# Reordering the gathers, expert products, input transposes and normalisation within one pipelined turn of the mixture-of-experts stage

A Trainium2 kernel in raw Bass, reviewed for correctness before it was run.

## The reference

~~~python
import numpy as np
import jax
import jax.numpy as jnp
def _softmax(x, axis=-1):
    return jax.nn.softmax(x, axis=axis)
def _gelu(x):
    return jax.nn.gelu(x, approximate=True)
def _silu(x):
    return jax.nn.silu(x)
def _sigmoid(x):
    return jax.nn.sigmoid(x)
def _layernorm(x, axis=-1, eps=1e-05):
    m = jnp.mean(x, axis=axis, keepdims=True)
    v = jnp.var(x, axis=axis, keepdims=True)
    return (x - m) / jnp.sqrt(v + eps)
def _scatter_add(tgt, idx, src, axis=0):
    return tgt.at[idx].add(src)
def _segment_sum(src, seg, n):
    return jax.ops.segment_sum(src, seg, n)
kernel_name = 'mk_macaron_d2_jaxref_r8_ccd573'
def setup_inputs(seed: int=0):
    np.random.seed(seed)
    _w = jnp.asarray
    def _L0_attn_setup():
        import jax, jax.numpy as jnp
        import numpy as np
        import math
        D_MODEL = 128
        N_HEADS = 16
        LATENT = 32
        key = jax.random.key(seed)
        ks = jax.random.split(key, 9)
        B, T, C, L = (2, 256, D_MODEL, LATENT)
        s = 0.02
        return {'x': jax.random.normal(ks[0], (B, T, C), dtype=jnp.float32), 'Wq': jax.random.normal(ks[1], (C, C), dtype=jnp.float32) * s, 'bq': jnp.zeros((C,), dtype=jnp.float32), 'Wkd': jax.random.normal(ks[2], (C, 2 * L), dtype=jnp.float32) * s, 'bkd': jnp.zeros((2 * L,), dtype=jnp.float32), 'Wku': jax.random.normal(ks[3], (L, 2 * C), dtype=jnp.float32) * s, 'bku': jnp.zeros((2 * C,), dtype=jnp.float32), 'Wo': jax.random.normal(ks[4], (C, C), dtype=jnp.float32) * s, 'bo': jnp.zeros((C,), dtype=jnp.float32)}
    _L0_attn_in = _L0_attn_setup()
    def _L0_ffn_setup():
        import jax, jax.numpy as jnp
        import numpy as np
        DIM = 128
        HIDDEN = 384
        SCALE = 1.0 / 127.0
        def _dequant(w_int, dtype):
            return w_int.astype(dtype) * jnp.asarray(SCALE, dtype)
        key = jax.random.key(seed)
        k_x, k_g, k_u, k_d = jax.random.split(key, 4)
        x = jax.random.normal(k_x, (4, 256, DIM), dtype=jnp.float32)
        w_gate = jax.random.randint(k_g, (HIDDEN, DIM), -127, 128, dtype=jnp.int32)
        w_up = jax.random.randint(k_u, (HIDDEN, DIM), -127, 128, dtype=jnp.int32)
        w_down = jax.random.randint(k_d, (DIM, HIDDEN), -127, 128, dtype=jnp.int32)
        return {'x': x, 'w_gate': w_gate, 'w_up': w_up, 'w_down': w_down}
    _L0_ffn_in = _L0_ffn_setup()
    def _L1_attn_setup():
        import jax, jax.numpy as jnp
        import numpy as np
        HEADS = 16
        KERNEL_SIZE = 4
        STRIDE = 2
        DIM = 128
        key = jax.random.key(seed)
        k1, k2, k3, k4 = jax.random.split(key, 4)
        B, L, C = (4, 512, DIM)
        x = jax.random.normal(k1, (B, L, C), dtype=jnp.float32)
        w_qkv = jax.random.normal(k2, (C, 3 * C), dtype=jnp.float32) * C ** (-0.5)
        w_out = jax.random.normal(k3, (C, C), dtype=jnp.float32) * C ** (-0.5)
        b_out = jax.random.normal(k4, (C,), dtype=jnp.float32) * 0.01
        return {'x': x, 'w_qkv': w_qkv, 'w_out': w_out, 'b_out': b_out}
    _L1_attn_in = _L1_attn_setup()
    def _L1_ffn_setup():
        import jax, jax.numpy as jnp
        import numpy as np
        D_MODEL = 128
        D1, D2 = (32, 32)
        F1, F2 = (64, 64)
        E = 64
        TOP_K = 2
        def kmoe(x_flat, W_router, A, B, scale, bias, d_in1, d_in2, d_out1, d_out2, top_k):
            logits = x_flat @ W_router.T
            vals, idx = jax.lax.top_k(logits, top_k)
            probs = jax.nn.softmax(vals, axis=-1)
            xs = x_flat.reshape(-1, d_in1, d_in2)
            Ag = A[idx]
            Bg = B[idx]
            Y = jnp.einsum('nkoi,nij,nkpj->nkop', Ag, xs, Bg)
            out = jnp.einsum('nkop,nk->nop', Y, probs).reshape(-1, d_out1 * d_out2)
            return out * scale + bias
        key = jax.random.key(seed)
        ks = jax.random.split(key, 12)
        s = 0.02
        return {'x': jax.random.normal(ks[0], (4, 256, D_MODEL), dtype=jnp.float32), 'W_up': jax.random.normal(ks[1], (E, D1 * D2), dtype=jnp.float32) * s, 'A_up': jax.random.normal(ks[2], (E, F1, D1), dtype=jnp.float32) * s, 'B_up': jax.random.normal(ks[3], (E, F2, D2), dtype=jnp.float32) * s, 'scale_up': jnp.ones((1,), dtype=jnp.float32), 'bias_up': jnp.zeros((F1 * F2,), dtype=jnp.float32), 'W_down': jax.random.normal(ks[4], (E, F1 * F2), dtype=jnp.float32) * s, 'A_down': jax.random.normal(ks[5], (E, D1, F1), dtype=jnp.float32) * s, 'B_down': jax.random.normal(ks[6], (E, D2, F2), dtype=jnp.float32) * s, 'scale_down': jnp.ones((1,), dtype=jnp.float32), 'bias_down': jnp.zeros((D1 * D2,), dtype=jnp.float32)}
    _L1_ffn_in = _L1_ffn_setup()
    _d = {'L0_attn_x': _L0_attn_in['x'], 'L0_attn_Wq': _L0_attn_in['Wq'], 'L0_attn_bq': _L0_attn_in['bq'], 'L0_attn_Wkd': _L0_attn_in['Wkd'], 'L0_attn_bkd': _L0_attn_in['bkd'], 'L0_attn_Wku': _L0_attn_in['Wku'], 'L0_attn_bku': _L0_attn_in['bku'], 'L0_attn_Wo': _L0_attn_in['Wo'], 'L0_attn_bo': _L0_attn_in['bo'], 'L0_ffn_w_gate': _L0_ffn_in['w_gate'], 'L0_ffn_w_up': _L0_ffn_in['w_up'], 'L0_ffn_w_down': _L0_ffn_in['w_down'], 'L1_attn_w_qkv': _L1_attn_in['w_qkv'], 'L1_attn_w_out': _L1_attn_in['w_out'], 'L1_attn_b_out': _L1_attn_in['b_out'], 'L1_ffn_W_up': _L1_ffn_in['W_up'], 'L1_ffn_A_up': _L1_ffn_in['A_up'], 'L1_ffn_B_up': _L1_ffn_in['B_up'], 'L1_ffn_scale_up': _L1_ffn_in['scale_up'], 'L1_ffn_bias_up': _L1_ffn_in['bias_up'], 'L1_ffn_W_down': _L1_ffn_in['W_down'], 'L1_ffn_A_down': _L1_ffn_in['A_down'], 'L1_ffn_B_down': _L1_ffn_in['B_down'], 'L1_ffn_scale_down': _L1_ffn_in['scale_down'], 'L1_ffn_bias_down': _L1_ffn_in['bias_down']}
    _x0 = _d['L0_attn_x']
    _d['L0_attn_x'] = jax.random.normal(jax.random.fold_in(jax.random.key(seed), 1), (16, 512, 128), dtype=_x0.dtype)
    del _x0
    return _d
def reference(L0_attn_x, L0_attn_Wq, L0_attn_bq, L0_attn_Wkd, L0_attn_bkd, L0_attn_Wku, L0_attn_bku, L0_attn_Wo, L0_attn_bo, L0_ffn_w_gate, L0_ffn_w_up, L0_ffn_w_down, L1_attn_w_qkv, L1_attn_w_out, L1_attn_b_out, L1_ffn_W_up, L1_ffn_A_up, L1_ffn_B_up, L1_ffn_scale_up, L1_ffn_bias_up, L1_ffn_W_down, L1_ffn_A_down, L1_ffn_B_down, L1_ffn_scale_down, L1_ffn_bias_down):
    def _L0_attn_ref(x, Wq, bq, Wkd, bkd, Wku, bku, Wo, bo):
        import jax, jax.numpy as jnp
        import numpy as np
        import math
        D_MODEL = 128
        N_HEADS = 16
        LATENT = 32
        B, T, C = x.shape
        H = N_HEADS
        D = C // H
        L = LATENT
        q = (x @ Wq + bq).reshape(B, T, H, D)
        kv_latent = jax.nn.gelu(x @ Wkd + bkd, approximate=False)
        lat = kv_latent[..., :L] + kv_latent[..., L:]
        kv = lat @ Wku + bku
        k = kv[..., :C].reshape(B, T, H, D)
        v = kv[..., C:].reshape(B, T, H, D)
        scale = 1.0 / math.sqrt(D)
        attn = jnp.einsum('bqhd,bkhd->bhqk', q, k) * scale
        causal = jnp.tril(jnp.ones((T, T), dtype=bool))
        attn = jnp.where(causal, attn, -jnp.inf)
        attn = jax.nn.softmax(attn, axis=-1)
        out = jnp.einsum('bhqk,bkhd->bqhd', attn, v).reshape(B, T, C)
        return out @ Wo + bo
    def _L0_ffn_ref(x, w_gate, w_up, w_down):
        import jax, jax.numpy as jnp
        import numpy as np
        DIM = 128
        HIDDEN = 384
        SCALE = 1.0 / 127.0
        def _dequant(w_int, dtype):
            return w_int.astype(dtype) * jnp.asarray(SCALE, dtype)
        wg = _dequant(w_gate, x.dtype)
        wu = _dequant(w_up, x.dtype)
        wd = _dequant(w_down, x.dtype)
        gate = jnp.einsum('bsd,hd->bsh', x, wg)
        up = jnp.einsum('bsd,hd->bsh', x, wu)
        h = jax.nn.silu(gate) * up
        return jnp.einsum('bsh,dh->bsd', h, wd)
    def _L1_attn_ref(x, w_qkv, w_out, b_out):
        import jax, jax.numpy as jnp
        import numpy as np
        HEADS = 16
        KERNEL_SIZE = 4
        STRIDE = 2
        DIM = 128
        B, L, C = x.shape
        ks, stride, heads = (KERNEL_SIZE, STRIDE, HEADS)
        hd = C // heads
        scale = C ** (-0.5)
        W = (L - ks) // stride + 1
        idx = jnp.arange(W)[:, None] * stride + jnp.arange(ks)[None, :]
        xw = x[:, idx]
        qkv = xw @ w_qkv
        q, k, v = jnp.split(qkv, 3, axis=-1)
        q = q.reshape(B, W, ks, heads, hd)
        k = k.reshape(B, W, ks, heads, hd)
        v = v.reshape(B, W, ks, heads, hd)
        dots = jnp.einsum('bwqhd,bwkhd->bwhqk', q, k) * scale
        attn = jax.nn.softmax(dots, axis=-1)
        o = jnp.einsum('bwhqk,bwkhd->bwqhd', attn, v).reshape(B, W, ks, C)
        o = o @ w_out + b_out
        out = jnp.zeros_like(x).at[:, idx.reshape(-1)].add(o.reshape(B, W * ks, C))
        return out
    def _L1_ffn_ref(x, W_up, A_up, B_up, scale_up, bias_up, W_down, A_down, B_down, scale_down, bias_down):
        import jax, jax.numpy as jnp
        import numpy as np
        D_MODEL = 128
        D1, D2 = (32, 32)
        F1, F2 = (64, 64)
        E = 64
        TOP_K = 2
        def kmoe(x_flat, W_router, A, B, scale, bias, d_in1, d_in2, d_out1, d_out2, top_k):
            logits = x_flat @ W_router.T
            vals, idx = jax.lax.top_k(logits, top_k)
            probs = jax.nn.softmax(vals, axis=-1)
            xs = x_flat.reshape(-1, d_in1, d_in2)
            Ag = A[idx]
            Bg = B[idx]
            Y = jnp.einsum('nkoi,nij,nkpj->nkop', Ag, xs, Bg)
            out = jnp.einsum('nkop,nk->nop', Y, probs).reshape(-1, d_out1 * d_out2)
            return out * scale + bias
        orig_shape = x.shape
        x_flat = x.reshape(-1, D1 * D2)
        h = kmoe(x_flat, W_up, A_up, B_up, scale_up, bias_up, D1, D2, F1, F2, TOP_K)
        h = jax.nn.gelu(h, approximate=False)
        y = kmoe(h, W_down, A_down, B_down, scale_down, bias_down, F1, F2, D1, D2, TOP_K)
        return y.reshape(*orig_shape[:-1], D_MODEL)
    x = L0_attn_x
    x = x + 0.5 * _L0_ffn_ref(_layernorm(x, axis=-1), L0_ffn_w_gate, L0_ffn_w_up, L0_ffn_w_down)
    x = x + _L0_attn_ref(_layernorm(x, axis=-1), L0_attn_Wq, L0_attn_bq, L0_attn_Wkd, L0_attn_bkd, L0_attn_Wku, L0_attn_bku, L0_attn_Wo, L0_attn_bo)
    x = x + 0.5 * _L0_ffn_ref(_layernorm(x, axis=-1), L0_ffn_w_gate, L0_ffn_w_up, L0_ffn_w_down)
    x = x + 0.5 * _L1_ffn_ref(_layernorm(x, axis=-1), L1_ffn_W_up, L1_ffn_A_up, L1_ffn_B_up, L1_ffn_scale_up, L1_ffn_bias_up, L1_ffn_W_down, L1_ffn_A_down, L1_ffn_B_down, L1_ffn_scale_down, L1_ffn_bias_down)
    x = x + _L1_attn_ref(_layernorm(x, axis=-1), L1_attn_w_qkv, L1_attn_w_out, L1_attn_b_out)
    x = x + 0.5 * _L1_ffn_ref(_layernorm(x, axis=-1), L1_ffn_W_up, L1_ffn_A_up, L1_ffn_B_up, L1_ffn_scale_up, L1_ffn_bias_up, L1_ffn_W_down, L1_ffn_A_down, L1_ffn_B_down, L1_ffn_scale_down, L1_ffn_bias_down)
    return x
_drawn_inputs = setup_inputs
def setup_inputs(seed=0):
    import zlib
    import numpy as np
    out = dict(_drawn_inputs(seed))
    spreads = {'L0_attn_bq': (0.0, 2.0),
     'L0_attn_bkd': (0.0, 2.0),
     'L0_attn_bku': (0.0, 2.0),
     'L0_attn_bo': (0.0, 2.0),
     'L1_ffn_bias_up': (0.0, 2.0),
     'L1_ffn_bias_down': (0.0, 2.0)}
    factors = {'L0_attn_Wq': 26.382,
     'L0_attn_Wkd': 32.341,
     'L0_attn_Wku': 8.0,
     'L0_attn_Wo': 8.0,
     'L1_attn_w_qkv': 8.0,
     'L1_attn_w_out': 8.0,
     'L1_attn_b_out': 64.0,
     'L1_ffn_W_up': 64.0,
     'L1_ffn_A_up': 64.0,
     'L1_ffn_B_up': 64.0,
     'L1_ffn_W_down': 64.0,
     'L1_ffn_A_down': 64.0,
     'L1_ffn_B_down': 64.0}
    for name, (base, spread) in spreads.items():
        noise = np.random.default_rng([zlib.crc32(name.encode()), seed]).standard_normal(out[name].shape)
        drawn = base * np.exp(spread * noise) if base else spread * noise
        out[name] = jnp.asarray(drawn.astype(out[name].dtype))
    for name, factor in factors.items():
        out[name] = (out[name] * factor).astype(out[name].dtype)
    return out
~~~

## The kernel before

This version passed the check below.

Parts that the change does not touch are left out, as marked.

~~~python
from contextlib import ExitStack
import numpy as np
import concourse.bass as bass
from concourse import mybir
F32 = mybir.dt.float32
BF16 = mybir.dt.bfloat16
I32 = mybir.dt.int32
U32 = mybir.dt.uint32
ALU = mybir.AluOpType
ACT = mybir.ActivationFunctionType
AX = mybir.AxisListType
P = 128
D = 128
RUN = 64
TOK = P * RUN
CH = 4
NCH = RUN // CH
HID = 384
HB = HID // P
EPS = 1e-5
BATCH, SEQ, HEADS, HD = 16, 512, 16, 8
LAT = 32
class Stage:
# ... lines 24 to 31 left out
    def sb(self, name, shape, dt=F32):
        return self.stack.enter_context(self.nc.sbuf_tensor(f"{self.name}_{name}", shape, dt))
    def ps(self, name, shape, dt=F32):
        return self.stack.enter_context(self.nc.psum_tensor(f"{self.name}_{name}", shape, dt))
    def sem(self, name):
        self.sems.append(self.nc.alloc_semaphore(f"{self.name}_{name}"))
# ... lines 38 to 51 left out
def setup(nc, keep, a):
    with Stage(nc, "setup") as st:
        raw = {n: st.sb(f"raw_{n}", [P, HB * D], I32) for n in ("gate", "up", "down")}
        deq = {n: st.sb(f"deq_{n}", [P, HB, D]) for n in ("gate", "up", "down")}
        turned_ps = [st.ps(f"turned{n}", [P, HB, P]) for n in range(3)]
        loaded_x, loaded_w, zeroed, made = (st.sem(n) for n in ("loaded_x", "loaded_w", "zeroed", "made"))
# ... lines 58 to 65 left out
        def _(act):
            act.dma_start(raw["gate"][:, :].rearrange("p (h d) -> p h d", h=HB),
                          a["L0_ffn_w_gate"].rearrange("(h p) d -> p h d", p=P)).then_inc(loaded_w, 16)
            act.dma_start(raw["up"][:, :].rearrange("p (h d) -> p h d", h=HB),
                          a["L0_ffn_w_up"].rearrange("(h p) d -> p h d", p=P)).then_inc(loaded_w, 16)
            act.dma_start(raw["down"][:, :], a["L0_ffn_w_down"]).then_inc(loaded_w, 16)
# ... lines 72 to 84 left out
        def _(dve):
            dve.wait_ge(loaded_w, 48)
            for n in ("gate", "up", "down"):
                nc.vector.tensor_scalar(deq[n][:, :, :].rearrange("p h d -> p (h d)"), raw[n][:, :],
                                        1.0 / 127.0, None, ALU.mult).then_inc(dequantized, 1)
# ... lines 90 to 93 left out
        def _(pe):
            pe.wait_ge(made, 1)
            for n, w in enumerate(("gate", "up", "down")):
                pe.wait_ge(dequantized, n + 1)
                for h in range(HB):
# ... lines 99 to 134 left out
def ffn(nc, keep, name):
    x, ident = keep["x"], keep["ident"]
    with Stage(nc, name) as st:
# ... lines 138 to 142 left out
        gate_ps = [st.ps(f"gate{k}", [P, CH * P]) for k in range(HB)]
        up_ps = [st.ps(f"up{k}", [P, CH * P]) for k in range(HB)]
        xn_ready, turned, xnT_ready, gated = (st.sem(n) for n in ("xn_ready", "turned", "xnT_ready", "gated"))
        silu_ready, h_ready, down_ready, added = (st.sem(n) for n in ("silu_ready", "h_ready", "down_ready", "added"))
        block = st.block()
        @block.vector
        def _(dve):
            def norm(c, k, ring=True):
                if ring:
                    dve.wait_ge(turned, c - 1)
                for t in range(CH):
                    ins = normalize(nc, keep, xn[k][:, t, :], c * CH + t)
                ins.then_inc(xn_ready, 1)
            def hidden(c, k, ring=True):
                if ring:
# ... lines 158 to 162 left out
            def add(c):
                dve.wait_ge(down_ready, c + 1)
                xs = x[:, bass.ds(c * CH, CH), :]
                nc.vector.scalar_tensor_tensor(out=xs, in0=down_ps[:, :, :], scalar=0.5, in1=xs,
                                               op0=ALU.mult, op1=ALU.add).then_inc(added, 1)
            norm(0, 0, False)
            norm(1, 1, False)
            hidden(0, 0, False)
            norm(2, 0)
            hidden(1, 1, False)
            add(0)
            with dve.Fori(1, NCH // 2 - 1) as j:
                norm(2 * j + 1, 1)
                hidden(2 * j, 0)
                add(2 * j - 1)
                norm(2 * j + 2, 0)
                hidden(2 * j + 1, 1)
                add(2 * j)
            norm(NCH - 1, 1)
            hidden(NCH - 2, 0)
            add(NCH - 3)
# ... lines 184 to 188 left out
        def _(pe):
            def turn(c, k, ring=True):
                pe.wait_ge(xn_ready, c + 1)
                if ring:
                    pe.wait_ge(xnT_ready, c)
# ... lines 194 to 258 left out
NEG = -1e30
NPAIR = HEADS // 2
SLOTS = 6
Q_PART = (0, 0, 1, 1, 0, 2)
K_PART = (0, 1, 0, 1, 2, 0)
ROWS = 16 * SLOTS
NG = 4
NSTEP = BATCH * NG
NKB = SEQ // P
def mla_project(nc, keep, a, st0, name):
    x, ident = keep["x"], keep["ident"]
    xnT, q_dram, k_dram, v_dram = st0
    with Stage(nc, name + "t") as st:
        xn = [st.sb(f"xn{k}", [P, CH, D]) for k in range(2)]
        turn_ps = [st.ps(f"turn{k}", [P, CH, P]) for k in range(2)]
        xn_ready, turned, copied = (st.sem(n) for n in ("xn_ready", "turned", "copied"))
        xnT_runs = xnT[:, :].rearrange("d (p r) -> d p r", r=RUN)
        block = st.block()
        @block.vector
        def _(dve):
            def norm(c, k, ring=True):
                if ring:
                    dve.wait_ge(turned, c - 1)
                for t in range(CH):
                    ins = normalize(nc, keep, xn[k][:, t, :], c * CH + t)
                ins.then_inc(xn_ready, 1)
            norm(0, 0, False)
            norm(1, 1, False)
            with dve.Fori(1, NCH // 2) as j:
                norm(2 * j, 0)
                norm(2 * j + 1, 1)
        @block.tensor
        def _(pe):
            def turn(c, k, ring=True):
                pe.wait_ge(xn_ready, c + 1)
                if ring:
                    pe.wait_ge(copied, c - 1)
# ... lines 296 to 312 left out
    with Stage(nc, name + "p") as st:
# ... lines 314 to 330 left out
        NST = 2 * SLOTS * 16
# ... lines 332 to 449 left out
EXP_UNITS = [(2 * SEQ, [(0, 0, 0), (SEQ, 1, 0)]),
             (2 * SEQ, [(0, 0, 1), (384, 0, 3), (SEQ, 1, 1), (SEQ + 384, 1, 3)]),
             (SEQ, [(0, 0, 2), (256, 1, 2)])]
EXP_AT = [0, 2 * SEQ, 4 * SEQ]
PROBS = 5 * SEQ
PROB_AT = {(hp, kb): EXP_AT[u] + c for u, (_, ps) in enumerate(EXP_UNITS) for c, hp, kb in ps}
MAX_UNITS = [(h, 1, 3) for h in range(4)] + [(h, 1, 2) for h in range(4)] + [(0, 2, 1), (2, 2, 1), (0, 4, 0)]
NEX, NMX = 2 * len(EXP_UNITS), len(MAX_UNITS)
def mla_attend(nc, keep, a, st0, name):
    ident, identb = keep["ident"], keep["identb"]
    xnT, q_dram, k_dram, v_dram = st0
    with Stage(nc, name) as st:
        QS = [st.sb(f"QS{k}", [P, NPAIR, SEQ], BF16) for k in range(2)]
        KS = [st.sb(f"KS{k}", [P, HEADS, SEQ], BF16) for k in range(2)]
        KP = [st.sb(f"KP{k}", [P, 2, SEQ], BF16) for k in range(2)]
# ... lines 465 to 571 left out
        def _(dve):
# ... lines 573 to 578 left out
            LINKED = 2
            def maxima(i, k):
# ... lines 581 to 583 left out
                for u, (h, n, qb) in enumerate(MAX_UNITS):
                    dve.wait_ge(max_mm, m * NMX + u + 1)
                    N = (qb + 1) * P
# ... lines 587 to 673 left out
        def _(pe):
# ... lines 675 to 744 left out
            def turn_raw(i, k):
                if there(i, k - 1):
                    s = 8 * i + k - 1
                    pe.wait_ge(raw_ready, s + 1)
                    if there(i, k + 3):
                        pe.wait_ge(m_ready, s + 5)
                    elif k % 4 == 1 and there(i, k - 2):
                        pe.wait_ge(batch_done, 2 * i + (k - 2) // 4 + 1)
                    elif there(i, k - 2):
                        pe.wait_ge(tok_ready, s)
                    for b in range(NKB):
# ... lines 756 to 811 left out
def mla(nc, keep, a, name):
    with ExitStack() as ctx:
        xnT = ctx.enter_context(nc.sbuf_tensor(f"{name}_xnT", [P, TOK], F32))
        q_dram = nc.dram_tensor(f"{name}_q", [NPAIR, ROWS, TOK], BF16, kind="Internal").ap()
        k_dram = nc.dram_tensor(f"{name}_k", [NPAIR, ROWS, TOK], BF16, kind="Internal").ap()
        v_dram = nc.dram_tensor(f"{name}_v", [P, BATCH * NKB, D], F32, kind="Internal").ap()
# ... lines 818 to 821 left out
E = 64
TOKS = 8
NS = RUN // TOKS
UI, UO = 32, 64
TAB = UI * UO
HALF = P // 2
MOE_TABLES = ("A_up", "B_up", "A_down", "B_down")
def moe_tables(nc, keep, a, tab, name):
    ident = keep["ident"]
    with Stage(nc, name) as st:
        raw = [st.sb(f"raw{k}", [P, TAB]) for k in range(2)]
        rest = [st.sb(f"rest{k}", [P, TAB]) for k in range(2)]
        second = [st.sb(f"second{k}", [P, TAB], BF16) for k in range(2)]
        router_up, router_down = st.sb("router_up", [E, TOKS, P]), st.sb("router_down", [E, UI, 2, UO])
        bias_rows, bias_left = st.sb("bias_rows", [UO, 2, UO]), st.sb("bias_left", [P, 2, UO])
        turn_ps = [st.ps(f"turn{k}", [P, TOKS, E]) for k in range(2)]
        loaded, loaded_r = [st.sem(f"loaded{k}") for k in range(2)], st.sem("loaded_r")
        link_sem, split_done, turned, copied = st.sem("link"), st.sem("split_done"), st.sem("turned"), st.sem("copied")
# ... lines 840 to 842 left out
        def _(sp):
            sp.dma_start(router_up[:, :, :], a["L1_ffn_W_up"].rearrange("e (t d) -> e t d", t=TOKS)).then_inc(loaded_r, 16)
            for h in range(2):
                sp.dma_start(router_down[:, :, h, :], a["L1_ffn_W_down"].rearrange("e (h o p) -> e h o p", h=2, p=UO)[:, h])\
# ... lines 847 to 852 left out
        def _(act):
# ... lines 854 to 859 left out
            for n in range(6):
                act.wait_ge(turned, n + 1)
                if n == 0:
                    out, src = tab["router_upT"][:, :, :], turn_ps[0][:, :, :]
                elif n == 1:
                    out, src = bias_left[:, 0, :], turn_ps[1][:, 0, :]
                else:
                    out, src = tab["router_downT"][:, (n - 2) * TOKS:(n - 1) * TOKS, :], turn_ps[n % 2][:, :, :]
                nc.scalar.copy(out, src).then_inc(copied, 1)
            act.wait_ge(copied, 6)
        @block.tensor
        def _(pe):
            pe.wait_ge(loaded_r, 8 * 16)
            for t in range(TOKS):
                mm = nc.tensor.transpose(turn_ps[0][:, t, :], router_up[:, t, :], ident[0:E, 0:E])
            mm.then_inc(turned, 1)
            nc.tensor.transpose(turn_ps[1][:, 0, :], bias_rows[:, :, :].rearrange("o h p -> o (h p)"),
                                ident[0:UO, 0:UO]).then_inc(turned, 1)
            for n in range(4):
                pe.wait_ge(copied, n + 1)
                for t in range(TOKS):
                    mm = nc.tensor.transpose(turn_ps[n % 2][:, t, :], router_down[:, n * TOKS + t, :, :].rearrange("e h p -> e (h p)"),
                                             ident[0:E, 0:E])
                mm.then_inc(turned, 1)
# ... lines 884 to 933 left out
def moe(nc, keep, tab, name):
    x, ident, identb = keep["x"], keep["ident"], keep["identb"]
    with Stage(nc, name) as st:
        xn = st.sb("xn", [P, TOKS, D])
        xnT = st.sb("xnT", [P, TOKS, P])
        xsT = st.sb("xsT", [P, 32, 2, UI])
        Bu, Au = st.sb("Bu", [P, 32, UO]), st.sb("Au", [P, 32, UO])
# ... lines 941 to 958 left out
        misc = [st.ps(f"misc{k}", [P, 512]) for k in range(2)]
        names = ("xn_ready", "turned_x", "log_mm", "logits", "one_ready", "pow_in", "pow_done",
                 "probs_ready", "oh_turned", "spread_mm", "free0", "free1", "gat_mm",
                 "gat_read", "z_mm", "z_read", "h_mm", "h_ready", "hR_ready", "pe_passed", "dve_passed",
                 "xsT_ready", "y_mm", "y_read", "x_done", "link", "zeroed", "x_biased")
        S = {n: st.sem(n) for n in names}
# ... lines 965 to 977 left out
        def has(s, d):
            return not isinstance(s, int) or 0 <= s + d < NS
        def before(s, j, up):
            if not isinstance(s, int) or 0 < s < NS:
                return 2 * up * s - up + j
            return j if s == 0 else 2 * up * NS - 2 * up + j
        def uses(s, j):
            if isinstance(s, int) and s == -1:
# ... lines 986 to 994 left out
        def _(pe):
            def gather(s, j):
                if j < 16:
                    m, w, q = j // 8, "BA"[j // 4 % 2], j % 4
# ... lines 999 to 1023 left out
            def z_free(s, j):
                if j % 8 >= 2 or not isinstance(s, int) or s > 0:
                    pe.wait_ge(S["z_read"], before(s, j, 8) - 1)
            def up_right(s, m, u):
                if u == 0:
                    pe.wait_ge(S["gat_read"], before(s, 8 * m + 4, 16))
# ... lines 1030 to 1037 left out
                mm.then_inc(S["z_mm"], 1)
            def up_left(s, m, u):
                if u == 0:
                    pe.wait_ge(S["gat_read"], before(s, 8 * m + 8, 16))
# ... lines 1042 to 1068 left out
            def down_left(s, u):
# ... lines 1070 to 1076 left out
                    for h in range(2):
                        for m in range(2):
                            rows, g = slice(64 * h, 64 * h + 64), 2 * h + m
                            for k in range(2):
                                mm = nc.tensor.matmul(y_ps[32 * g:32 * g + 32, n, :], Ad[rows, m, n, k, :],
                                                      Bd[rows, m, n, k, :], start=(k == 0), stop=(k == 1))
                if u == 7:
                    mm.then_inc(S["y_mm"], 1)
            def router(s, down, t0, t1):
                use, steps = (0, UI) if down else (3, TOKS)
                if t0 == 0:
                    if down:
                        pe.wait_ge(S["hR_ready"], s)
                    else:
                        for b in range(2):
                            pe.wait_ge(S[f"free{b}"], uses(s, 2) + 1)
                    pe.wait_ge(S["free0"], uses(s, use))
                for t in range(t0, t1):
                    half = slice(64 * (t % 2), 64 * (t % 2) + 64)
                    if down:
                        lhs, rhs = tab["router_downT"][:, t, :], hR[:, t, :]
                    else:
                        lhs, rhs = tab["router_upT"][:, t, :], xnT[:, t, :]
                    mm = nc.tensor.matmul(misc[0][half, 0:P], lhs, rhs, start=(t < 2), stop=(t >= (UI if down else TOKS) - 2))
                if t1 == steps:
                    mm.then_inc(S["log_mm"], 1)
            def logits(s, down):
                n = uses(s, 0 if down else 3)
                pe.wait_ge(S["free0"], n + 1)
                pe.wait_ge(S["free1"], n)
                nc.tensor.matmul(misc[1][:, 0:E], lgT[:, :], tab["spread"][:, :], start=True, stop=True).then_inc(S["logits"], 1)
            def choices(s, down):
                pe.wait_ge(S["one_ready"], routing(s, down) + 1)
                pe.wait_ge(S["free0"], uses(s, 1 if down else 4))
                for k in range(2):
                    mm = nc.tensor.transpose(misc[0][:, :].bitcast(BF16)[:, k * P:(k + 1) * P], onehot[k][:, :], identb[:, :])
                mm.then_inc(S["oh_turned"], 1)
                pe.wait_ge(S["probs_ready"], routing(s, down) + 1)
                pe.wait_ge(S["free1"], uses(s, 1 if down else 4))
                if down:
                    mm = nc.tensor.matmul(misc[1][:, 0:P], tab["pick_half"][:, :], spreadp[:, :, :].rearrange("p k c -> p (k c)"),
                                          start=True, stop=True)
                else:
                    for k in range(2):
                        mm = nc.tensor.matmul(misc[1][:, 0:HALF], tab[f"pick{k}"][:, :], spreadp[:, k, :],
                                              start=(k == 0), stop=(k == 1))
                mm.then_inc(S["spread_mm"], 1)
            def turn_x(s):
                pe.wait_ge(S["xn_ready"], s + 2)
                for b in range(2):
                    if not (isinstance(s, int) and s == -1):
                        pe.wait_ge(S[f"free{b}"], uses(s, 2))
                    for t in range(4):
                        mm = nc.tensor.transpose(misc[b][:, t * P:(t + 1) * P], xn[:, 4 * b + t, :], ident[:, :])
                    mm.then_inc(S["turned_x"], 1)
            def turn(s, k):
                up, down, nxt = has(s, 0), has(s, -1), has(s, 1)
                if up:
                    for u in range(4):
                        up_right(s, 0, u)
                        gather(s, 4 + u)
                        if down and u == 1:
                            logits(s, True)
                elif down:
                    logits(s, True)
                if up:
                    for u in range(4):
                        up_left(s, 0, u)
                        gather(s, 8 + u)
                    for u in range(4):
                        up_right(s, 1, u)
                        gather(s, 12 + u)
                        if down and u == 1:
                            choices(s, True)
                elif down:
                    choices(s, True)
                if nxt:
                    turn_x(s)
                for u in range(4):
                    if up:
                        up_left(s, 1, u)
                    if down:
                        gather(s, 16 + u)
                if nxt:
                    router(s, False, 0, TOKS)
                for u in range(4):
                    if down:
                        down_right(s, 0, u, 1 - k)
                        gather(s, 20 + u)
                    if nxt and u == 0:
                        logits(s, False)
                for u in range(4):
                    if down:
                        down_right(s, 1, u, 1 - k)
                        gather(s, 24 + u)
                for u in range(4):
                    if down:
                        gather(s, 28 + u)
                    if nxt and u == 1:
                        choices(s, False)
                if up:
                    router(s + 1, True, 0, UI // 2)
                for u in range(8):
                    if down:
                        down_left(s, u)
                    if nxt and u % 2:
                        gather(s + 1, u // 2)
                    if up:
                        router(s + 1, True, UI // 2 + 2 * u, UI // 2 + 2 * u + 2)
            turns(pe, turn)
        @block.vector
        def _(dve):
            def norm(s):
                if not (isinstance(s, int) and s == -1):
                    dve.wait_ge(S["turned_x"], 2 * s + 2)
                    dve.wait_ge(S["xsT_ready"], 8 * s + 8)
                for t in range(TOKS):
                    ins = normalize(nc, keep, xn[:, t, :], s * TOKS + TOKS + t)
                ins.then_inc(S["xn_ready"], 1)
            def square(s, u):
                m, h, k = u // 4, u // 2 % 2, u % 2
                if u == 0:
                    dve.wait_ge(S["xn_ready"], s + 1)
                src, dst = 64 * h + 32 * m, 64 * h + 32 * k
                nc.vector.transpose(xsT[dst:dst + 32, :, k, :].rearrange("j n i -> j i n"),
                                    xn[src:src + 32, :, :].rearrange("n t (c j) -> n (t c) j", j=32))\
                  .then_inc(S["xsT_ready"], 1)
            def placed(s, j):
                dve.wait_ge(S["gat_mm"], before(s, j, 16) + 1)
                src = gat_ps[j % 2][:, :].rearrange("n (c j) -> n c j", j=32)
                if j < 16:
                    q, dst = j % 4, (Bu, Au)[j // 4 % 2]
                    out = dst[:, :, q * 16:q * 16 + 16].rearrange("j n c -> j c n")
                else:
                    t, m, q = (j - 16) // 8, (j - 16) // 4 % 2, j % 4
                    if j % 8 == 0 and not (isinstance(s, int) and s == 1):
                        dve.wait_ge(S["y_mm"], s - 1)
                    dst = (Bd, Ad)[t]
                    out = dst[:, m, :, q // 2, q % 2 * 16:q % 2 * 16 + 16].rearrange("j n c -> j c n")
                nc.vector.transpose(out, src).then_inc(S["gat_read"], 1)
            def weigh_up(s, m, u):
                dve.wait_ge(S["z_mm"], before(s, 4 * m + u, 8) + 1)
                if u == 0 and m == 0:
                    dve.wait_ge(S["free1"], uses(s - 1, 4) + 1)
                c = 32 * m + 8 * u
                nc.vector.tensor_tensor(Zu[:, 8 * u:8 * u + 8, :], z_ps[u % 2][:, :, :],
                                        probu[:, c:c + 8].unsqueeze(2).broadcast_to([P, 8, UO]), ALU.mult)\
                  .then_inc(S["z_read"], 1)
            def weigh_down(s, m, u):
                dve.wait_ge(S["z_mm"], before(s, 8 + 4 * m + u, 8) + 1)
                if m == 0 and u == 0:
                    dve.wait_ge(S["free1"], uses(s, 1) + 1)
                c = 32 * m + 8 * u
                nc.vector.tensor_tensor(Bd[:, m, 8 * u:8 * u + 8, :, :],
                                        z_ps[u % 2][:, :, :].rearrange("p n (k c) -> p n k c", k=2),
                                        probd[:, :, c:c + 8].rearrange("p k n -> p n k").unsqueeze(3)
                                        .broadcast_to([P, 8, 2, 32]), ALU.mult).then_inc(S["z_read"], 1)
            def route(s, down, part):
                r = routing(s, down)
                LINKS = 7
                def link(n, ins):
                    ins.then_inc(S["link"], 1)
                def linked(n):
                    dve.wait_ge(S["link"], r * LINKS + n)
                if part == 0:
                    dve.wait_ge(S["logits"], r + 1)
                    nc.vector.tensor_copy(lg[:, :], misc[1][:, 0:E]).then_inc(S["free1"], 1)
                    dve.wait_ge(S["free1"], uses(s, 0 if down else 3) + 1)
                    pass_waits(dve, S["dve_passed"])
                    link(1, nc.vector.max(out=top[:, :], in_=lg[:, :]))
                    linked(1)
                    nc.vector.tensor_tensor(gap[:, :], top[:, 1:2], top[:, 0:1], ALU.subtract).then_inc(S["pow_in"], 1)
                    link(2, nc.vector.max_index(out=topi[:, :], in_max=top[:, :], in_values=lg[:, :]))
                elif part == 1:
                    linked(2)
                    link(3, nc.vector.tensor_copy(chosen[:, :], topi[:, 0:2]))
                    dve.wait_ge(S["pow_done"], r + 1)
                    link(4, nc.vector.tensor_scalar(den[:, :], ratio[:, :], 1.0, None, ALU.add))
                elif part == 2:
                    if not (isinstance(s, int) and s == -1):
                        dve.wait_ge(S["oh_turned"], r)
                    linked(4)
                    for k in range(2):
                        ins = nc.vector.tensor_scalar(onehot[k][:, :], tab["expert_no"][:, :, :].rearrange("p a e -> p (a e)"),
                                                      chosen[:, k:k + 1], None, ALU.is_equal)
                    ins.then_inc(S["one_ready"], 1)
                    link(5, nc.vector.reciprocal(prob[:, 0:1], den[:, :]))
                else:
                    if not (isinstance(s, int) and s == -1):
                        dve.wait_ge(S["spread_mm"], r)
                    linked(5)
                    link(6, nc.vector.tensor_tensor(prob[:, 1:2], ratio[:, :], prob[:, 0:1], ALU.mult))
                    scale = tab["scale_down" if down else "scale_up"][:, 0:1]
                    link(7, nc.vector.tensor_scalar(spreadp[:, 0, :], tab["spread"][:, :], prob[:, 0:1], scale, ALU.mult, ALU.mult))
                    linked(7)
                    nc.vector.tensor_scalar(spreadp[:, 1, :], tab["spread"][:, :], prob[:, 1:2], scale, ALU.mult, ALU.mult)\
                      .then_inc(S["probs_ready"], 1)
            def turn_back(s):
                dve.wait_ge(S["y_mm"], s)
                nc.vector.transpose(ytok.rearrange("n (o p) -> n p o", p=32),
                                    y_ps[:, :, :].rearrange("o n p -> o p n")).then_inc(S["y_read"], 1)
            def add(s):
                dve.wait_ge(S["y_read"], s)
                dve.wait_ge(S["x_biased"], s)
                xs = x[:, bass.ds(s * TOKS - TOKS, TOKS), :].rearrange("p t d -> p (t d)")
                nc.vector.tensor_tensor(xs, xs, ytok, ALU.add).then_inc(S["x_done"], 1)
            def turn(s, k):
                up, down, nxt, ended = has(s, 0), has(s, -1), has(s, 1), has(s, -2)
                for u in range(4):
                    if up:
                        weigh_up(s, 0, u)
                        placed(s, 4 + u)
                    if ended and u == 1:
                        turn_back(s - 1)
                    if ended and u == 3:
                        add(s - 1)
                for u in range(4):
                    if up:
                        placed(s, 8 + u)
                    if down:
                        route(s, True, u)
                    if up:
                        square(s, 4 + u)
                if nxt:
                    norm(s)
                if up:
                    for u in range(4):
                        weigh_up(s, 1, u)
                        placed(s, 12 + u)
                if down:
                    for u in range(4):
                        placed(s, 16 + u)
                    for u in range(4):
                        weigh_down(s, 0, u)
                        placed(s, 20 + u)
                for u in range(4):
                    if down:
                        weigh_down(s, 1, u)
                        placed(s, 24 + u)
                    if nxt and u > 0:
                        route(s, False, u - 1)
                for u in range(4):
                    if down:
                        placed(s, 28 + u)
                    if nxt and u == 0:
                        route(s, False, 3)
                if nxt:
                    for u in range(4):
                        square(s + 1, u)
                        placed(s + 1, u)
            nc.vector.memset(xsT[:, :, :, :], 0.0).then_inc(S["zeroed"], 1)
            dve.wait_ge(S["zeroed"], 1)
            turns(dve, turn)
            turn_back(NS)
            add(NS)
            dve.wait_ge(S["x_done"], NS)
        @block.gpsimd
        def _(pool):
            def turn(s, k):
                if has(s, 0):
                    pool.wait_ge(S["xn_ready"], s + 1)
                    xs = x[:, bass.ds(s * TOKS, TOKS), :].rearrange("p t d -> p (t d)")
                    nc.gpsimd.tensor_tensor(xs, xs, tab["bias_down"][:, :], ALU.add).then_inc(S["x_biased"], 1)
                for down in (True, False):
                    if has(s, -1 if down else 1):
                        r = routing(s, down)
                        pool.wait_ge(S["pow_in"], r + 1)
                        nc.gpsimd.tensor_tensor(ratio[:, :], tab["euler"][:, :], gap[:, :], ALU.pow).then_inc(S["pow_done"], 1)
            turns(pool, turn)
        @block.scalar
        def _(act):
            def copy_logits(s, down):
                act.wait_ge(S["log_mm"], routing(s, down) + 1)
                if not (isinstance(s, int) and s == -1):
                    act.wait_ge(S["logits"], routing(s, down))
                nc.scalar.copy(lgT[:, :], misc[0][:, 0:P]).then_inc(S["free0"], 1)
            def copy_choices(s, down):
                r = routing(s, down)
                act.wait_ge(S["oh_turned"], r + 1)
                turned = misc[0][:, :].bitcast(BF16)[:, 0:2 * P]
                if down:
                    nc.scalar.copy(ohTd[:, :, :], turned.rearrange("e (k n) -> e k n", k=2)).then_inc(S["free0"], 1)
                else:
                    if has(s, 0):
                        act.wait_ge(S["gat_mm"], before(s, 16, 16))
                    for k in range(2):
                        ins = nc.scalar.copy(ohTu[:, :, :, k, :].rearrange("e m h n -> e h m n"),
                                             turned[:, k * P:(k + 1) * P].rearrange("e (h m n) -> e h m n", h=2, m=2))
                    ins.then_inc(S["free0"], 1)
                act.wait_ge(S["spread_mm"], r + 1)
                if down:
                    nc.scalar.copy(probd[:, :, :], misc[1][:, 0:P].rearrange("p (k c) -> p k c", k=2)).then_inc(S["free1"], 1)
                else:
                    if has(s, 0):
                        act.wait_ge(S["z_read"], before(s, 8, 8))
                    nc.scalar.copy(probu[:, :], misc[1][:, 0:HALF]).then_inc(S["free1"], 1)
# ... lines 1373 to 1394 left out
            def turn(s, k):
                up, down, nxt = has(s, 0), has(s, -1), has(s, 1)
                if down:
                    copy_logits(s, True)
                if up:
                    for u in range(4):
                        gelu(s, 0, u, k)
                if down:
                    copy_choices(s, True)
                if nxt:
                    copy_turned(s)
                if up:
                    for u in range(4):
                        gelu(s, 1, u, k)
                if nxt:
                    copy_logits(s, False)
                if up:
                    for_router(s, k)
                if nxt:
                    copy_choices(s, False)
            turns(act, turn)
WR = 8
WCH = RUN // WR
WKEYS = 6
WSCALE = D ** -0.5
def window(nc, keep, a, name):
    x, ident = keep["x"], keep["ident"]
    with Stage(nc, name) as st:
# ... lines 1423 to 1443 left out
        out_ps = st.ps("out", [P, WR, D])
        names = ("loaded", "zeroed", "masks", "xn_ready", "filled", "moved", "carried", "prod_ready", "reduced", "link",
                 "dif_ready", "exp_done", "masked", "weighed", "accumulated", "oT_moved", "projected", "biased",
                 "added")
        S = {n: st.sem(n) for n in names}
# ... lines 1449 to 1475 left out
        def _(pe):
# ... lines 1477 to 1481 left out
            def halo():
                pe.wait_ge(S["xn_ready"], 1)
                for t in range(4):
                    mm = nc.tensor.transpose(bank[0][:, t, :], xn[:, t, :], ident[:, :])
# ... lines 1486 to 1494 left out
            def turn_chunk(c):
                pe.wait_ge(S["xn_ready"], c + 2)
                for b in range(2):
                    into = take(c, b)
# ... lines 1499 to 1539 left out
        def _(act):
# ... lines 1541 to 1581 left out
            def turn(c, k):
# ... lines 1583 to 1586 left out
                if not isinstance(c, int) or c + 1 < WCH:
                    move_chunk(c + 1, 1 - k)
                elif c + 1 == WCH:
                    nc.scalar.copy(kk[1 - k][:, 4:6, :], k_end[:, :, :])
                    nc.scalar.copy(vv[1 - k][:, 4:6, :], v_end[:, :, :]).then_inc(S["moved"], 1)
# ... lines 1592 to 1618 left out
        def _(dve):
            def edges():
                for n, at in enumerate((0, 7)):
# ... lines 1622 to 1625 left out
                    dve.wait_ge(S["masks"], 3 * n + 3)
            def norm(c):
                if not (isinstance(c, int) and c == 0):
                    dve.wait_ge(S["filled"], fill(c - 1, 1) + 1)
                else:
                    dve.wait_ge(S["filled"], 1)
                for t in range(WR):
                    ins = normalize(nc, keep, xn[:, t, :], c * WR + t)
                ins.then_inc(S["xn_ready"], 1)
            def scores(c):
                t0, t1 = rows(c)
# ... lines 1637 to 1703 left out
            for t, r in enumerate((RUN - 2, RUN - 1, 0, 1)):
                ins = normalize(nc, keep, xn[:, t, :], r)
            ins.then_inc(S["xn_ready"], 1)
            dve.wait_ge(S["loaded"], 48)
            def turn(c, k):
                if not isinstance(c, int) or c + 1 < WCH:
                    norm(c + 1)
                if not isinstance(c, int) or c >= 0:
                    scores(c)
# ... lines 1713 to 1729 left out
def macaron(nc, a, out, stages=range(6)):
    def allocate(ctx, shapes):
        return {n: ctx.enter_context(nc.sbuf_tensor(n, shape, dt)) for n, (shape, dt) in shapes.items()}
    Stage.used = []
    with ExitStack() as ctx:
# ... lines 1735 to 1750 left out
        tab = allocate(ctx, {
            **{w: ([P, TAB], BF16) for w in MOE_TABLES}, **{w + "3": ([P, TAB], BF16) for w in MOE_TABLES},
            "router_upT": ([P, TOKS, E], F32), "router_downT": ([P, UI, E], F32), "bias_up": ([P, 2, UO], BF16),
            "both": ([P, P], BF16),
            "bias_down": ([P, TOKS * D], F32), "scale_up": ([P, 1], F32), "scale_down": ([P, 1], F32),
            "expert_no": ([P, 2, E], F32), "spread": ([P, HALF], F32), "pick_half": ([P, P], F32),
            "pick0": ([P, P], F32), "pick1": ([P, P], F32), "euler": ([P, 1], F32)})
# ... lines 1758 to 1769 left out
_INS = ['L0_attn_x', 'L0_attn_Wq', 'L0_attn_bq', 'L0_attn_Wkd', 'L0_attn_bkd', 'L0_attn_Wku', 'L0_attn_bku',
# ... lines 1771 to 1774 left out
def kernel(**inputs):
# ... lines 1776 to 1779 left out
    for name in _INS:
        v = np.ascontiguousarray(inputs[name])
        arrays[f"in_{name}"] = v
        args[name] = nc.dram_tensor(f"in_{name}", v.shape, mybir.dt.from_np(v.dtype), kind="ExternalInput").ap()
    out = nc.dram_tensor("out_x", (BATCH, SEQ, D), F32, kind="ExternalOutput").ap()
# ... lines 1785 to 1788 left out
~~~

## The change

Each turn of `moe` overlaps the up-projection of one step with the down-projection of the previous step and the routing of the next. The change issues each gather ahead of the expert product beside it on the tensor engine, and makes the vector engine place gathered tables before it weighs products, so neither engine idles on the other. `norm` is split into four pieces that fill the gaps between the `placed(s, 16 + u)` calls, and `turn_x`, `router` and `logits` move later to match. Arithmetic and buffers are unchanged.

~~~diff
--- before.py
+++ after.py
@@ -1130,46 +1130,43 @@
                         mm = nc.tensor.transpose(misc[b][:, t * P:(t + 1) * P], xn[:, 4 * b + t, :], ident[:, :])
                     mm.then_inc(S["turned_x"], 1)
             def turn(s, k):
                 up, down, nxt = has(s, 0), has(s, -1), has(s, 1)
+                for u in range(4):
+                    if up:
+                        gather(s, 4 + u)
+                        up_right(s, 0, u)
+                    if down and u == 1:
+                        logits(s, True)
                 if up:
                     for u in range(4):
-                        up_right(s, 0, u)
-                        gather(s, 4 + u)
-                        if down and u == 1:
-                            logits(s, True)
-                elif down:
-                    logits(s, True)
-                if up:
-                    for u in range(4):
+                        gather(s, 8 + u)
                         up_left(s, 0, u)
-                        gather(s, 8 + u)
-                    for u in range(4):
+                for u in range(4):
+                    if up:
+                        gather(s, 12 + u)
                         up_right(s, 1, u)
-                        gather(s, 12 + u)
-                        if down and u == 1:
-                            choices(s, True)
-                elif down:
-                    choices(s, True)
+                    if down and u == 1:
+                        choices(s, True)
+                for u in range(4):
+                    if down:
+                        gather(s, 16 + u)
+                    if up:
+                        up_left(s, 1, u)
                 if nxt:
                     turn_x(s)
                 for u in range(4):
-                    if up:
-                        up_left(s, 1, u)
                     if down:
-                        gather(s, 16 + u)
-                if nxt:
-                    router(s, False, 0, TOKS)
-                for u in range(4):
-                    if down:
+                        gather(s, 20 + u)
                         down_right(s, 0, u, 1 - k)
-                        gather(s, 20 + u)
-                    if nxt and u == 0:
+                    if nxt and u == 1:
+                        router(s, False, 0, TOKS)
+                    if nxt and u == 2:
                         logits(s, False)
-                for u in range(4):
-                    if down:
+                if down:
+                    for u in range(4):
+                        gather(s, 24 + u)
                         down_right(s, 1, u, 1 - k)
-                        gather(s, 24 + u)
                 for u in range(4):
                     if down:
                         gather(s, 28 + u)
                     if nxt and u == 1:
@@ -1178,22 +1175,23 @@
                     router(s + 1, True, 0, UI // 2)
                 for u in range(8):
                     if down:
                         down_left(s, u)
-                    if nxt and u % 2:
+                    if nxt and u % 2 == 0:
                         gather(s + 1, u // 2)
                     if up:
                         router(s + 1, True, UI // 2 + 2 * u, UI // 2 + 2 * u + 2)
             turns(pe, turn)
         @block.vector
         def _(dve):
-            def norm(s):
-                if not (isinstance(s, int) and s == -1):
+            def norm(s, u):
+                if u == 0 and not (isinstance(s, int) and s == -1):
                     dve.wait_ge(S["turned_x"], 2 * s + 2)
                     dve.wait_ge(S["xsT_ready"], 8 * s + 8)
-                for t in range(TOKS):
+                for t in range(2 * u, 2 * u + 2):
                     ins = normalize(nc, keep, xn[:, t, :], s * TOKS + TOKS + t)
-                ins.then_inc(S["xn_ready"], 1)
+                if u == 3:
+                    ins.then_inc(S["xn_ready"], 1)
             def square(s, u):
                 m, h, k = u // 4, u // 2 % 2, u % 2
                 if u == 0:
                     dve.wait_ge(S["xn_ready"], s + 1)
@@ -1283,37 +1281,37 @@
             def turn(s, k):
                 up, down, nxt, ended = has(s, 0), has(s, -1), has(s, 1), has(s, -2)
                 for u in range(4):
                     if up:
+                        placed(s, 4 + u)
                         weigh_up(s, 0, u)
-                        placed(s, 4 + u)
                     if ended and u == 1:
                         turn_back(s - 1)
                     if ended and u == 3:
                         add(s - 1)
                 for u in range(4):
                     if up:
                         placed(s, 8 + u)
+                        square(s, 4 + u)
                     if down:
                         route(s, True, u)
-                    if up:
-                        square(s, 4 + u)
-                if nxt:
-                    norm(s)
                 if up:
                     for u in range(4):
+                        placed(s, 12 + u)
                         weigh_up(s, 1, u)
-                        placed(s, 12 + u)
+                for u in range(4):
+                    if down:
+                        placed(s, 16 + u)
+                    if nxt:
+                        norm(s, u)
                 if down:
                     for u in range(4):
-                        placed(s, 16 + u)
-                    for u in range(4):
+                        placed(s, 20 + u)
                         weigh_down(s, 0, u)
-                        placed(s, 20 + u)
                 for u in range(4):
                     if down:
+                        placed(s, 24 + u)
                         weigh_down(s, 1, u)
-                        placed(s, 24 + u)
                     if nxt and u > 0:
                         route(s, False, u - 1)
                 for u in range(4):
                     if down:
~~~

## The check

The check is the build for the chip, then a run in the instruction-level simulator with its race detector on. The run must end, and the outputs must be finite and agree with the reference within bounds. The ways it can end:

A. it passes
B. a data race: two accesses to the same memory (SBUF, PSUM or DRAM) that nothing orders, a PSUM bank conflict among them
C. a semaphore race: a wait that different increments can meet, or an increment or clear that is not ordered with a wait and can change what the wait sees
D. deadlock or hang: instructions wait on each other for ever, whether the build finds the cycle, the simulator stops, or the run times out
E. NaN or inf turns up in an output or on the way
F. wrong values: finite, but they differ from the reference by more than the check allows
G. a read of memory that was never written or still holds another tile's data, or an access out of bounds
H. the build refuses the kernel: no space, an operand or instruction that the hardware rules do not allow, or a check of the builder such as low-precision accumulation
I. the chip stops the program with an error

## The review, before the run

**Gather ring.** Gathers keep the order 4..31, then 0..3 of the next step, on both PE and DVE. `before(s, j, 16)` therefore still counts correctly. `gat_ps[j % 2]` stays a ring of two, and each `placed` waits for its own `gat_mm`. Safe.

**Au.** `placed(s, 4)` now runs before `weigh_up(s, 0, 0)`, so that wait no longer protects the previous readers. The wait on `gat_mm` does: gather 4 follows `up_left(s - 1, 1, 3)` on PE, and matmuls complete in order. Likewise `gather(s, 12)` follows `up_left(s, 0, 3)`. Safe.

**Bu and xsT.** `placed(s, 8)` and `square(s, 4)` still follow `weigh_up(s, 0, 3)`, whose `z_mm` wait covers all of `up_right(s, 0, *)`. `placed(s + 1, 0)` follows `weigh_up(s, 1, 3)`. Safe.

**Bd and Ad.** `placed` still waits for `y_mm` at j = 16 and 24. Each weighing waits for its own product. Safe.

**z ring.** Products keep their order, and DVE places gather 4+u before weighing u, matching PE's gather then product. No cycle.

**misc banks.** The order remains down logits, down choices, `turn_x`, `router(False)`, `logits(False)`, `choices(False)`. The `uses` indices still fit.

**norm.** The four calls cover t = 0..7 and increment `xn_ready` once, at u == 3. The waits sit at u == 0. Because `norm(s, 3)` now follows `placed(s, 19)`, `turn_x` must follow gather 19 on PE, and it does.

**Edges.** In turn -1 only the `nxt` parts run; in turn NS only the `down` parts and, on the vector engine, the `ended` parts run. The moved conditions preserve both.

**Least trusted place: `turn_x` against the scalar engine's order.** PE previously ran `choices(s, True)`, `turn_x(s)`, then `up_left(s, 1, u)`. It now runs all four `up_left(s, 1, u)` first and `turn_x(s)` afterwards. The scalar block is untouched:

`if nxt: copy_turned(s)` comes before `for u in range(4): gelu(s, 1, u, k)`.

So ACT cannot start any `gelu(s, 1, u)` until `copy_turned(s)` has seen `turned_x` from `turn_x(s)`. The question is whether PE can finish four `up_left(s, 1, u)` without a gelu of the same half. That depends on how many banks hold the up product.

- One u covers 8 tokens in each of two 64-row halves. The result is [128, 8, 64] fp32, which is 2 KiB per partition, or one bank. A half needs four such results.
- `gat_ps` takes 2 banks of 512 fp32, `z_ps` 2, `misc` 2, and `y_ps` ([128, 32, 32] fp32) 2. That is all eight banks that the Trainium skill's PSUM page gives.
- The up product must therefore share banks. `y_ps` is the natural host, being free between `turn_back` and `down_left`. It gives a ring of two.

The body of `up_left` is not shown, but with two banks u = 2 must wait until `gelu(s, 1, 0)` has read the bank. No other reader could free it, since the visible DVE code never reads h.

Turn 0 has `up` and `nxt` both true:

- PE issues `up_left(0, 1, 0)` and `(0, 1, 1)` into banks freed by `gelu(0, 0, 2)` and `(0, 0, 3)`, then stops at `up_left(0, 1, 2)` for `gelu(0, 1, 0)`.
- ACT has finished `gelu(0, 0, *)` and sits in `copy_turned(0)`. `turned_x` is 2 from turn -1 and must go beyond 2.
- `turn_x(0)` is behind `up_left(0, 1, 3)` on PE.

This is a closed cycle between PE and ACT. DVE finishes `norm(0, *)` and then waits in `route(0, False, 0)` for `logits`, which PE never reaches. The old order had no cycle because `turn_x` came before the second half. The matching fix is to move `copy_turned(s)` after the `gelu(s, 1, u)` loop.

A pass would need four free banks for h, and the visible tensors leave no room. Values and numerics are otherwise unaffected.

Chances: A 7%, B 2%, C 1%, D 87%, E 0.5%, F 1%, G 0.5%, H 0.5%, I 0.5%.

Forecast: D

## The result

The version deadlocked.

~~~text
DeadlockException: Deadlock detected!
simulate(): machine quiescent with 51 timeline(s) still parked — deadlock:
  core 0 I-14562: parked on SemWait { wait: SyncWait { sync_type: semaphore, id: 123, ant_name: Some("moe0_logits"), wait_mode: sem_ge_imm, wait_value: Some(2), wait_reg: None }, receive_overhead_ns: 7 }
  core 0 I-14564: parked on DeviceAcquire { device: Engine { engine: DVE, component: WAIT_STAGE }, role: OTHER, parts: DeviceParts { mask: 65535, mode: 0 } }
  core 0 I-16027: parked on SemWait { wait: SyncWait { sync_type: semaphore, id: 130, ant_name: Some("moe0_pow_in"), wait_mode: sem_ge_imm, wait_value: Some(2), wait_reg: None }, receive_overhead_ns: 35 }
  core 0 I-16029: parked on DeviceAcquire { device: Engine { engine: Pool, component: WAIT_STAGE }, role: OTHER, parts: DeviceParts { mask: 65535, mode: 0 } }
  core 0 I-16031: parked on DeviceAcquire { device: Engine { engine: Pool, component: WAIT_STAGE }, role: OTHER, parts: DeviceParts { mask: 65535, mode: 0 } }
  core 0 I-16033: parked on DeviceAcquire { device: Engine { engine: Pool, component: WAIT_STAGE }, role: OTHER, parts: DeviceParts { mask: 65535, mode: 0 } }
  core 0 I-16035: parked on DeviceAcquire { device: Engine { engine: Pool, component: WAIT_STAGE }, role: OTHER, parts: DeviceParts { mask: 65535, mode: 0 } }
  core 0 I-16123: parked on SemWait { wait: SyncWait { sync_type: semaphore, id: 101, ant_name: Some("moe0_turned_x"), wait_mode: sem_ge_imm, wait_value: Some(3), wait_reg: None }, receive_overhead_ns: 8 }
  core 0 I-16125: parked on DeviceAcquire { device: Engine { engine: Activation, component: WAIT_STAGE }, role: OTHER, parts: DeviceParts { mask: 65535, mode: 0 } }
  core 0 I-16127: parked on DeviceAcquire { device: Engine { engine: Activation, component: WAIT_STAGE }, role: OTHER, parts: DeviceParts { mask: 65535, mode: 0 } }
  core 0 I-16129: parked on DeviceAcquire { device: Engine { engine: Activation, component: WAIT_STAGE }, role: OTHER, parts: DeviceParts { mask: 65535, mode: 0 } }
  core 0 I-16131: parked on DeviceAcquire { device: Engine { engine: Activation, component: WAIT_STAGE }, role: OTHER, parts: DeviceParts { mask: 65535, mode: 0 } }
  core 0 I-16133: parked on DeviceAcquire { device: Engine { engine: Activation, component: WAIT_STAGE }, role: OTHER, parts: DeviceParts { mask: 65535, mode: 0 } }
  core 0 I-16135: parked on DeviceAcquire { device: Engine { engine: Activation, component: WAIT_STAGE }, role: OTHER, parts: DeviceParts { mask: 65535, mode: 0 } }
[cut]
~~~

## The repair

A later version passed the same check. Against the failing version:

~~~diff
--- before.py
+++ after.py
@@ -1393,24 +1393,23 @@
             def turn(s, k):
                 up, down, nxt = has(s, 0), has(s, -1), has(s, 1)
                 if down:
                     copy_logits(s, True)
                 if up:
                     for u in range(4):
                         gelu(s, 0, u, k)
                 if down:
                     copy_choices(s, True)
-                if nxt:
-                    copy_turned(s)
                 if up:
                     for u in range(4):
                         gelu(s, 1, u, k)
                 if nxt:
+                    copy_turned(s)
                     copy_logits(s, False)
                 if up:
                     for_router(s, k)
                 if nxt:
                     copy_choices(s, False)
             turns(act, turn)
 WR = 8
 WCH = RUN // WR
 WKEYS = 6
~~~

## Which parts matter

Each of these was run through the same check:

- only the part of the repair at lines 1402 to 1403 (from `if nxt:`) of the failing version: deadlocked, as before
- only the part of the repair at lines 1408 to 1408 (from `copy_logits(s, False)`) of the failing version: failed with a data race ("RaceCondition: Single-core race (core 0) / WRITE(moe0_xnT) without proper synchronization with prior op WRITE(moe0_xnT) which is Activation instruction #758, but this WRITE is only synchronized with Activation instructions through #757. / Prior Instruction I-16104 : ACT TensorCopy wait:S[moe0_turned_x]>=1 out=[dt.float32@moe0_xnT_set:[[1024, 128], [1, 512]]] in=[dt.float32@moe0_misc0_set:[[512, 128], [1, 512]]]  update:S[moe0_free0]++1")

## Why

The fault lies between two orders that stopped agreeing. The change moved `turn_x(s)` on the tensor engine (PE) behind all four `up_left(s, 1, u)`. The scalar engine's `turn` still ran `copy_turned(s)` ahead of the loop over `gelu(s, 1, u, k)`.

The code order on PE in a turn with `up` and `nxt` is `up_left(s, 1, 0..3)`, then `turn_x(s)`. On the scalar engine it is `gelu(s, 0, 0..3)`, `copy_turned(s)`, then `gelu(s, 1, 0..3)`.

Turn -1 has only `nxt`, so neither half exists, and its two transposed banks raise `turned_x` to 2. Turn 0 is the first with both. The three printed waits fit it:

- **Scalar engine:** `moe0_turned_x` with `wait_value: Some(3)` is the first wait of `copy_turned(0)`. The increment it needs is in `turn_x(0)`.
- **Vector engine:** `moe0_logits` with value 2 is `route(0, False, 0)`. By then it has issued `norm(0, 3)`, `placed(0, 15)` and `weigh_up(0, 1, 3)`. PE is therefore past `up_right(0, 1, 3)`.
- **Pool:** `moe0_pow_in` with value 2 comes from that same `route` call, so Pool only waits behind the vector engine.

PE thus stands between `up_right(0, 1, 3)` and the end of the first bank in `turn_x(0)`. The printed list is cut before any PE line, and, apart from the `gat_read` wait of `up_left` at u = 0, which `placed(0, 15)` meets, the waits inside `up_left` and `gelu` are left out. The repair fills the gap: in turn 0 it lets `gelu(0, 1, u)` run before `turned_x` reaches 3, and that frees PE. So an `up_left(0, 1, u)` waits, directly or through another semaphore, for a gelu of its own half. That gelu is behind `copy_turned(0)`, which waits for `turn_x(0)`, which is behind that `up_left`.

The repair is one move in two pieces: `copy_turned(s)` leaves its place before the second gelu loop and reappears just after it. The scalar engine then follows PE's order, and the whole version passed. It removes the cycle itself; it does not silence a check.

The runs of the parts show that neither piece stands alone.

- Removing the early call only still deadlocked. With no copy at all, nothing raises `free0` and `free1` for use 2, and `router(-1, False, 0, TOKS)` waits for `uses(s, 2) + 1`. That stop would come in turn -1; its parked waits are not printed.
- Adding the late call only leaves two calls. In turn -1 nothing lies between them, so a second copy writes `moe0_xnT` with no wait on the first. The reported race names a prior write with `wait:S[moe0_turned_x]>=1`, which is the first bank of turn -1. That run stops before it can say anything about the deadlock.

The rest of the change stayed in the passing version: the gather and product swaps, the split `norm`, and the moved `router`, `logits` and `gather(s + 1, u // 2)`. None of it is at fault alone. The split `norm` does bar the other obvious remedy. `norm(s, 3)` follows `placed(s, 19)`, so putting `turn_x(s)` back ahead of `gather(s, 19)` would make PE and the vector engine wait on each other once `down` is true (not run).

The evidence does not settle at which u PE stopped, on which semaphore, or which PSUM banks hold the up product.

## On a chip

It would hang a chip too: each engine follows its own program order, and no engine can reach the increment that another waits for, so the execute would run into its timeout. This rests on the order in the code, on the dependence of `up_left` on `gelu` inferred above, and on the Trainium skill's page "Debugging Trainium Hangs", which lists unsatisfiable semaphore waits as a cause of hangs; no chip run is shown.

## The review in hindsight

The review chose D and named the right cycle. The deciding step was to set PE's new order beside an engine that the change had not touched: "`if nxt: copy_turned(s)` comes before `for u in range(4): gelu(s, 1, u, k)`." It also placed the stop in turn 0, saw the vector engine waiting in `route(0, False, 0)`, and named the move that later passed.

One link rests on inference. The review held that the up product has "a ring of two" and that PE stops "at `up_left(0, 1, 2)`". It got there by sizing PSUM tensors whose declarations are mostly left out and by guessing `y_ps` as host. The outcome agrees with some dependence of `up_left` on `gelu` within the half, but no PE line is printed, so the ring depth and the value of u stay unconfirmed. The review did say that the body of `up_left` was not shown.

It did not follow the wait on to Pool, whose `pow_in` wait hangs on the same `route` call. That changes nothing in the verdict.

## What to carry to other kernels

When work is reordered on one in-order engine, write the new order beside the unchanged order of every engine that exchanges semaphores with it. If A now comes before B on one engine, look for an engine that takes the partner of B before the partner of A, and ask whether A can finish without its partner. Test the first turn in which both parts are active; the prologue turn here had only one and ran through. Move a call as one edit, since here removing it without adding it deadlocked and adding it without removing it raced.
